# A change to a kernel

A Trainium2 kernel in Tile for eight cores. Each change is traced through the code before it is run; then its result is given, and at the end why.

## The inputs

From the reference program:

~~~python
kernel_name = 'mk_flamingo_gated_d2_seqx_r4_5016f5'
~~~

The reference program's inputs, by name, type and shape, before any split over the cores:

~~~text
x: bfloat16 [8, 256, 512]
ctx_2048: bfloat16 [8, 256, 512]
g_xattn: bfloat16 [2]
g_ffn: bfloat16 [2]
L0_xattn_Wh: bfloat16 [4, 128, 128]
L0_xattn_wg_w: bfloat16 [512, 512]
L0_xattn_wo_w: bfloat16 [512, 512]
L0_xattn_gn_gamma: bfloat16 [512]
L0_xattn_gn_beta: bfloat16 [512]
L0_ffn_W_up: bfloat16 [512, 512]
L0_ffn_W_down: bfloat16 [512, 512]
L0_ffn_W_gate: bfloat16 [8, 512]
L0_ffn_W_expert: bfloat16 [512, 512]
L1_ffn_w_gate: bfloat16 [512, 64]
L1_ffn_w_shared_up: bfloat16 [512, 256]
L1_ffn_w_shared_down: bfloat16 [128, 512]
L1_ffn_w_up: bfloat16 [64, 512, 128]
L1_ffn_w_down: bfloat16 [64, 64, 512]
~~~

## The kernel

This version passes the check below.

~~~python
from contextlib import ExitStack
import ml_dtypes
import numpy as np
import concourse.bass as bass
from concourse import mybir
BF = mybir.dt.bfloat16
HF = mybir.dt.float16
F32 = mybir.dt.float32
ALU = mybir.AluOpType
ACT = mybir.ActivationFunctionType
AX = mybir.AxisListType
NC8 = [list(range(8))]
D = 512
NE = 64
NPAIR = 33
GUARD_ENGINES = (mybir.EngineType.PE, mybir.EngineType.Activation, mybir.EngineType.DVE)
NWARM = 60
SC = float(1.0 / np.sqrt(32.0))
def input_shard_spec():
    return {"x": (None, ("core_a", "core_b", "hbm"), None)}
def _tables():
    S, H = 256, 4
    gam = 1.0 - 2.0 ** (-5.0 - np.arange(H, dtype=np.float64))
    idx = np.arange(S, dtype=np.float64)
    expo = idx[None, :] - idx[:, None]
    Dm = np.where(expo[None] <= 0, gam[:, None, None] ** expo[None], 0.0)
    Dn = Dm / np.sqrt(Dm.sum(-1))[:, None, :]
    Dn = Dn / np.sqrt(128.0)
    dn = np.zeros((8, 128, 256), np.float32)
    for c in range(8):
        dn[c] = Dn[:, 32 * c : 32 * c + 32, :].reshape(128, 256)
    pre = np.zeros((8, 4, 2, 8, 256), np.float32)
    b = np.arange(8)
    for c in range(8):
        for half in range(2):
            bp = 4 * half + np.arange(4)
            for R in range(8):
                m = (bp[:, None] < b[None, :]) | ((bp[:, None] == b[None, :]) & (R < c))
                pre[c, :, half, R, :] = np.repeat(m.astype(np.float32), 32, axis=1)
    p = np.arange(128)
    tri = ((p[:, None] < p[None, :]) & (p[:, None] // 32 == p[None, :] // 32)).astype(np.float32)
    bind = (p[:, None] // 32 == np.arange(4)[None, :]).astype(np.float32)
    return dn, pre, tri, bind
def kernel(tc, ins, outs):
    nc = tc.nc
    V, S, G, PE, SY = nc.vector, nc.scalar, nc.gpsimd, nc.tensor, nc.sync
    dn, pre, tri, bind = _tables()
    bf = ml_dtypes.bfloat16
    dn_d = nc.inline_tensor(dn, name="dn_tab")
    pre_d = nc.inline_tensor(pre.astype(bf), name="pre_tab")
    cst_d = nc.inline_tensor(np.concatenate([np.eye(128, dtype=np.float32), tri, bind], axis=1).astype(bf), name="cst_tab")
    idh_d = nc.inline_tensor(np.eye(128, dtype=np.float16), name="idh_tab")
    pid = nc.sync.partition_id()
    S.preload_act_table_set("exp_and_others")
    with ExitStack() as st:
        pool = st.enter_context(tc.sbuf_pool(name="sb", bufs=1))
        work = st.enter_context(tc.sbuf_pool(name="wk", bufs=2))
        ps = st.enter_context(tc.psum_pool(name="ps", bufs=2))
        psu = st.enter_context(tc.psum_pool(name="psu", bufs=4))
        acc = st.enter_context(tc.psum_pool(name="acc", bufs=1))
        dram = st.enter_context(tc.tile_pool(name="dr", bufs=1, space=bass.MemoryType.DRAM))
        stA = st.enter_context(ExitStack())
        pa_ = stA.enter_context(tc.sbuf_pool(name="sba", bufs=1))
        small = [False]
        nbank = [0]
        def bank(dt=F32, n=512, name="bk"):
            nbank[0] += 1
            if small[0] or nbank[0] % 3 == 0:
                return ps.tile([128, n], dt, name=name, tag="bk")
            return psu.tile([128, n], dt, name=name, tag="up")
        def big_bank(name):
            return psu.tile([128, 512], F32, name=name, tag="up")
        def evac2(out, in_, n):
            V.tensor_copy(out[:, 0 : n // 2], in_[:, 0 : n // 2])
            S.copy(out[:, n // 2 : n], in_[:, n // 2 : n])
        warm = pa_.tile([128, D], BF, name="warm")
        V.memset(warm[:], 0.0)
        def warm_up(n, cols=256):
            pw_ = acc.tile([128, D], F32, name="pwarm", tag="y1")
            for _ in range(n):
                PE.matmul(out=pw_[:, 0:cols], lhsT=warm[:, 0:128], rhs=warm[:, 0:cols], start=True, stop=True)
        cst = pool.tile([128, 260], BF, name="cst")
        idh = pool.tile([128, 128], HF, name="idh")
        xb = pa_.tile([128, 2, D], BF, name="xb")
        ctx = pa_.tile([128, 16, D], BF, name="ctx")
        wh = pa_.tile([128, 4, 128], BF, name="wh")
        wg = pa_.tile([128, 4, D], BF, name="wg")
        wo = pa_.tile([128, 4, D], BF, name="wo")
        wup = pa_.tile([128, 4, D], BF, name="wup")
        wdn = pa_.tile([128, 4, D], BF, name="wdn")
        wex = pa_.tile([128, 4, D], BF, name="wex")
        wgt = pa_.tile([8, D], BF, name="wgt")
        cown = pool.tile([128, 2, D], BF, name="cown")
        dnm = pa_.tile([128, 256], F32, name="dnm")
        prem = pool.tile([4, 2, 8, 256], BF, name="prem")
        gam = pa_.tile([128, D], BF, name="gam")
        bet = pa_.tile([128, D], BF, name="bet")
        gates = pool.tile([128, 4], BF, name="gates")
        wgate1 = pool.tile([128, 4, NE], BF, name="wgate1")
        wsu = pool.tile([128, 4, 256], BF, name="wsu")
        wup1 = pool.tile([128, NE, 4, 128], BF, name="wup1")
        def ktile(w):
            return w[:, :].rearrange("(k p) d -> p k d", p=128)
        def bcast(v, n):
            return v[:].rearrange("(o n) -> o n", o=1).to_broadcast([128, n])
        SY.dma_start(out=xb[:], in_=ins["x"][:, :, :].rearrange("b j d -> (b j) d").rearrange("(t p) d -> p t d", p=128))
        SY.dma_start(out=idh[:], in_=idh_d[:, :])
        SY.dma_start(out=cst[:], in_=cst_d[:, :])
        SY.dma_start(out=wh[:], in_=ins["L0_xattn_Wh"][:, :, :].rearrange("h d e -> d h e"))
        cf = ins["ctx_2048"][:, :, :].rearrange("b s d -> (b s) d").rearrange("(q p) d -> p q d", p=128)
        for i in range(4):
            SY.dma_start(out=ctx[:, 4 * i : 4 * i + 4, :], in_=cf[:, 4 * i : 4 * i + 4, :])
        SY.dma_start(out=dnm[:], in_=dn_d[bass.ds(pid, 1), :, :].rearrange("o p t -> (o p) t"))
        SY.dma_start(out=wg[:], in_=ktile(ins["L0_xattn_wg_w"]))
        SY.dma_start(out=gam[:], in_=bcast(ins["L0_xattn_gn_gamma"], D))
        SY.dma_start(out=bet[:], in_=bcast(ins["L0_xattn_gn_beta"], D))
        SY.dma_start(out=gates[:, 0:2], in_=bcast(ins["g_xattn"], 2))
        SY.dma_start(out=gates[:, 2:4], in_=bcast(ins["g_ffn"], 2))
        SY.dma_start(out=wo[:], in_=ktile(ins["L0_xattn_wo_w"]))
        SY.dma_start(out=wup[:], in_=ktile(ins["L0_ffn_W_up"]))
        SY.dma_start(out=wdn[:], in_=ktile(ins["L0_ffn_W_down"]))
        SY.dma_start(out=wex[:], in_=ktile(ins["L0_ffn_W_expert"]))
        SY.dma_start(out=wgt[:], in_=ins["L0_ffn_W_gate"][:, :])
        for T in range(2):
            SY.dma_start(out=cown[:, T, :], in_=ins["ctx_2048"][4 * T : 4 * T + 4, bass.ds(pid * 32, 32), :])
        SY.dma_start(out=wgate1[:], in_=ins["L1_ffn_w_gate"][:, :].rearrange("(p k) e -> p k e", k=4))
        SY.dma_start(out=prem[:], in_=pre_d[bass.ds(pid, 1), :, :, :, :].rearrange("o b h r t -> (o b) h r t"))
        SY.dma_start(out=wsu[:], in_=ins["L1_ffn_w_shared_up"][:, :].rearrange("(p k) e -> p k e", k=4))
        upv = ins["L1_ffn_w_up"][:, :, :].rearrange("e (p k) h -> p e k h", k=4)
        for i in range(8):
            SY.dma_start(out=wup1[:, 8 * i : 8 * i + 8, :, :], in_=upv[:, 8 * i : 8 * i + 8, :, :])
        ident = cst[:, 0:128]
        trim = cst[:, 128:256]
        bindm = cst[:, 256:260]
        nhalf = pool.tile([128, 2], F32, name="nhalf")
        G.memset(nhalf[:], -0.5)
        one4 = pool.tile([4, 1], BF, name="one4")
        G.memset(one4[:], 1.0)
        warm_up(14)
        def ln_stats(src, eps, name):
            st6 = work.tile([128, 6], F32, name=name + "s")
            mv = work.tile([128, 2], F32, name=name + "m")
            rs = work.tile([128, 1], F32, name=name + "r")
            V.bn_stats(out=st6[:], in_=src)
            V.bn_aggr(out=mv[:], in_=st6[:])
            V.tensor_scalar(out=rs[:], in0=mv[:, 1:2], scalar1=eps, scalar2=None, op0=ALU.add)
            G.tensor_tensor(out=rs[:], in0=rs[:], in1=nhalf[:, 0:1], op=ALU.pow)
            return mv, rs
        def layernorm(src, out, name):
            mv, rs = ln_stats(src, 1e-5, name)
            V.tensor_scalar(out=out, in0=src, scalar1=mv[:, 0:1], scalar2=rs[:], op0=ALU.subtract, op1=ALU.mult)
        def transpose_tile(src, dst, strided=False, name="ptt"):
            pt = bank(HF, 1024, name)
            for k in range(4):
                a = src[:, k::4] if strided else src[:, k * 128 : (k + 1) * 128]
                PE.transpose(out=pt[:, k * 128 : k * 128 + 128], in_=a, identity=idh[:])
            evac2(dst.rearrange("p k t -> p (k t)"), pt, 512)
        xf = pa_.tile([128, 2, D], F32, name="xf")
        xT1 = pa_.tile([128, 2, 4, 128], HF, name="xT1")
        for T in range(2):
            xn1 = work.tile([128, D], HF, name="xn")
            layernorm(xb[:, T, :], xn1[:], "l1")
            transpose_tile(xn1, xT1[:, T])
        G.tensor_copy(xf[:], xb[:])
        pw = bank(BF, 1024, "pw")
        whT = pa_.tile([128, 4, 128], BF, name="whT")
        for h in range(4):
            PE.transpose(out=pw[:, h * 128 : h * 128 + 128], in_=wh[:, h, :], identity=ident)
        evac2(whT[:].rearrange("p h e -> p (h e)"), pw, 512)
        pm = bank()
        mh = pa_.tile([128, 4, 128], BF, name="mh")
        for h in range(4):
            PE.matmul(out=pm[:, h * 128 : h * 128 + 128], lhsT=whT[:, h, :], rhs=whT[:, h, :], start=True, stop=True)
        evac2(mh[:].rearrange("p h e -> p (h e)"), pm, 512)
        qT = pa_.tile([128, 4, 256], BF, name="qT")
        for T in range(2):
            pq = bank()
            for h in range(4):
                PE.matmul(out=pq[:, h * 128 : h * 128 + 128], lhsT=mh[:, h, :], rhs=xT1[:, T, h, :], start=True, stop=True)
            V.tensor_copy(qT[:, 0:2, T * 128 : T * 128 + 128], pq[:, 0:256].rearrange("p (h t) -> p h t", h=2))
            S.copy(qT[:, 2:4, T * 128 : T * 128 + 128], pq[:, 256:512].rearrange("p (h t) -> p h t", h=2))
        ctxT = pa_.tile([128, 4, 8, 256], BF, name="ctxT")
        psc = acc.tile([128, 256], F32, name="psc", tag="y0")
        def scores(b):
            for h in range(4):
                PE.matmul(
                    out=psc[32 * h : 32 * h + 32, :], lhsT=qT[:, h, b * 32 : b * 32 + 32], rhs=ctxT[:, h, b, :],
                    start=b == 0, stop=b == 7, tile_position=(0, 32 * h),
                )
        for b in range(8):
            pt = bank(BF, 1024, "ptc")
            for h in range(4):
                for th in range(2):
                    PE.transpose(
                        out=pt[:, h * 256 + th * 128 : h * 256 + th * 128 + 128],
                        in_=ctx[:, 2 * b + th, h * 128 : h * 128 + 128], identity=ident,
                    )
            V.tensor_copy(ctxT[:, 0:2, b, :], pt[:, 0:512].rearrange("p (h t) -> p h t", h=2))
            S.copy(ctxT[:, 2:4, b, :], pt[:, 512:1024].rearrange("p (h t) -> p h t", h=2))
            if b:
                scores(b - 1)
        scores(7)
        am = pa_.tile([128, 256], F32, name="am")
        am1 = pa_.tile([128, 256], F32, name="am1")
        ab = pa_.tile([128, 256], BF, name="ab")
        V.tensor_tensor(out=am[:], in0=psc[:], in1=dnm[:], op=ALU.mult)
        V.tensor_scalar(out=am1[:], in0=am[:], scalar1=1.0, scalar2=None, op0=ALU.max)
        V.scalar_tensor_tensor(out=ab[:], in0=am[:], scalar=-1.0, in1=am1[:], op0=ALU.mult, op1=ALU.max)
        Wg_ = pa_.tile([128, 2, D], HF, name="Wg_")
        Wb_ = pa_.tile([128, 2, D], HF, name="Wb_")
        for T in range(2):
            pg = bank()
            for k in range(4):
                PE.matmul(out=pg[:], lhsT=xT1[:, T, k, :], rhs=wg[:, k, :], start=k == 0, stop=k == 3)
            wr = work.tile([128, D], HF, name="wr")
            S.activation(out=wr[:], in_=pg[:], func=ACT.Relu)
            V.tensor_tensor(out=Wg_[:, T, :], in0=wr[:], in1=gam[:], op=ALU.mult)
            V.tensor_tensor(out=Wb_[:, T, :], in0=wr[:], in1=bet[:], op=ALU.mult)
        pa = bank(BF, 1024, "pa")
        for th in range(2):
            PE.transpose(out=pa[:, th * 128 : th * 128 + 128], in_=ab[:, th * 128 : th * 128 + 128], identity=ident)
        aT = pa_.tile([128, 2, 128], BF, name="aT")
        evac2(aT[:].rearrange("p a b -> p (a b)"), pa, 256)
        oT = pa_.tile([128, 2, 4, 128], BF, name="oT")
        for T in range(2):
            po = bank()
            for h in range(4):
                for b in range(4):
                    for th in range(2):
                        PE.matmul(
                            out=po[:, h * 128 + b * 32 : h * 128 + b * 32 + 32],
                            lhsT=ctx[:, 2 * (4 * T + b) + th, h * 128 : h * 128 + 128], rhs=aT[:, th, h * 32 : h * 32 + 32],
                            start=th == 0, stop=th == 1,
                        )
            evac2(oT[:, T].rearrange("p h t -> p (h t)"), po, 512)
        wupT = pa_.tile([128, 4, D], BF, name="wupT")
        wdnT = pa_.tile([128, 4, D], BF, name="wdnT")
        for src, dst in ((wup, wupT), (wdn, wdnT)):
            for kk in range(2):
                pt = bank(BF, 1024, "ptw")
                for k2 in range(2):
                    for o in range(4):
                        PE.transpose(
                            out=pt[:, k2 * 512 + o * 128 : k2 * 512 + o * 128 + 128],
                            in_=src[:, o, (2 * kk + k2) * 128 : (2 * kk + k2) * 128 + 128], identity=ident,
                        )
                evac2(dst[:, 2 * kk : 2 * kk + 2, :].rearrange("p k o -> p (k o)"), pt, 1024)
        wgtT = pa_.tile([128, 4, 8], BF, name="wgtT")
        pt = bank(BF, 1024, "ptg")
        for k in range(4):
            PE.transpose(out=pt[:, k * 8 : k * 8 + 8], in_=wgt[:, k * 128 : k * 128 + 128], identity=ident[0:8, 0:8])
        S.copy(wgtT[:].rearrange("p k e -> p (k e)"), pt[:, 0:32])
        v1 = pool.tile([128, 4, 8, 33], BF, name="v1")
        G.memset(v1[:, :, :, 32:33], 1.0)
        pt = bank(BF, 1024, "ptv")
        for k in range(4):
            for T in range(2):
                PE.transpose(out=pt[:, k * 256 + T * 128 : k * 256 + T * 128 + 128], in_=cown[:, T, k * 128 : k * 128 + 128], identity=ident)
        for k in range(4):
            S.copy(v1[:, k, :, 0:32], pt[:, k * 256 : k * 256 + 256].rearrange("p (g c) -> p g c", g=8))
        kmax = pool.tile([4, 2], F32, name="kmax")
        for T in range(2):
            sq = work.tile([128, D], BF, name="sq")
            G.tensor_tensor(out=sq[:], in0=cown[:, T, :], in1=cown[:, T, :], op=ALU.mult)
            pn = bank()
            PE.matmul(out=pn[0:4, :], lhsT=bindm, rhs=sq[:], start=True, stop=True)
            V.reduce_max(out=kmax[:, T : T + 1], in_=pn[0:4, :], axis=AX.X)
        tg = pool.tile([128, 4], F32, name="tg")
        V.tensor_scalar(out=tg[:], in0=gates[:], scalar1=2.0, scalar2=80.0, op0=ALU.mult, op1=ALU.min)
        S.activation(out=tg[:], in_=tg[:], func=ACT.Exp)
        V.tensor_scalar(out=tg[:], in0=tg[:], scalar1=1.0, scalar2=None, op0=ALU.add)
        V.reciprocal(out=tg[:], in_=tg[:])
        V.tensor_scalar(out=tg[:], in0=tg[:], scalar1=-2.0, scalar2=1.0, op0=ALU.mult, op1=ALU.add)
        wyT = pa_.tile([128, 2, 4, 128], HF, name="wyT")
        x1 = pa_.tile([128, 2, D], F32, name="x1")
        pOs = []
        for T in range(2):
            pO = bank()
            pOs.append(pO)
            for h in range(4):
                PE.matmul(out=pO[:, h * 128 : h * 128 + 128], lhsT=oT[:, T, h, :], rhs=wh[:, h, :], start=True, stop=True)
        wys = []
        for T in range(2):
            mvo, rso = ln_stats(pOs[T][:], 1e-3, "lo")
            nmr = work.tile([128, 1], F32, name="nmr")
            V.scalar_tensor_tensor(out=nmr[:], in0=mvo[:, 0:1], scalar=-1.0, in1=rso[:], op0=ALU.mult, op1=ALU.mult)
            z = work.tile([128, D], HF, name="z")
            S.activation(out=z[:], in_=pOs[T][:], func=ACT.Identity, scale=rso[:], bias=nmr[:])
            wy = work.tile([128, D], HF, name="xn")
            V.tensor_tensor(out=z[:], in0=z[:], in1=Wg_[:, T, :], op=ALU.mult)
            V.tensor_tensor(out=wy[:], in0=z[:], in1=Wb_[:, T, :], op=ALU.add)
            wys.append(wy)
        for T in range(2):
            transpose_tile(wys[T], wyT[:, T])
        for T in range(2):
            p_ = bank()
            for k in range(4):
                PE.matmul(out=p_[:], lhsT=wyT[:, T, k, :], rhs=wo[:, k, :], start=k == 0, stop=k == 3)
            V.scalar_tensor_tensor(out=x1[:, T, :], in0=p_[:], scalar=tg[:, 0:1], in1=xf[:, T, :], op0=ALU.mult, op1=ALU.add)
        xT2 = pa_.tile([128, 2, 4, 128], HF, name="xT2")
        uT = pa_.tile([128, 2, 4, 128], HF, name="uT")
        x2 = pool.tile([128, 2, D], F32, name="x2")
        qb = pool.tile([128, 2, D], HF, name="qb")
        for T in range(2):
            xn2 = work.tile([128, D], HF, name="xn")
            layernorm(x1[:, T, :], xn2[:], "l2")
            transpose_tile(xn2, xT2[:, T])
        def ffn(T):
            pl = bank()
            for k in range(4):
                PE.matmul(out=pl[:, 0:8], lhsT=xT2[:, T, k, :], rhs=wgtT[:, k, :], start=k == 0, stop=k == 3)
            t8 = work.tile([128, 8], F32, name="t8")
            V.max(out=t8[:], in_=pl[:, 0:8])
            e2 = work.tile([128, 1], F32, name="e2")
            V.tensor_tensor(out=e2[:], in0=t8[:, 1:2], in1=t8[:, 0:1], op=ALU.subtract)
            S.activation(out=e2[:], in_=e2[:], func=ACT.Exp)
            r1 = work.tile([128, 1], F32, name="r1")
            V.tensor_scalar(out=r1[:], in0=e2[:], scalar1=1.0, scalar2=None, op0=ALU.add)
            V.reciprocal(out=r1[:], in_=r1[:])
            rw = work.tile([128, 1], F32, name="rw")
            V.scalar_tensor_tensor(out=rw[:], in0=e2[:], scalar=r1[:], in1=r1[:], op0=ALU.mult, op1=ALU.add)
            V.tensor_tensor(out=rw[:], in0=rw[:], in1=tg[:, 2:3], op=ALU.mult)
            pu = bank()
            for o in range(4):
                for k in range(4):
                    PE.matmul(out=pu[:, o * 128 : o * 128 + 128], lhsT=wupT[:, k, o * 128 : o * 128 + 128], rhs=xT2[:, T, k, :], start=k == 0, stop=k == 3)
            pe_ = bank()
            for k in range(4):
                PE.matmul(out=pe_[:], lhsT=xT2[:, T, k, :], rhs=wex[:, k, :], start=k == 0, stop=k == 3)
            ud = uT[:, T].rearrange("p k t -> p (k t)")
            V.tensor_scalar(out=ud[:, 0:256], in0=pu[:, 0:256], scalar1=0.0, scalar2=None, op0=ALU.max)
            S.activation(out=ud[:, 256:512], in_=pu[:, 256:512], func=ACT.Relu)
            V.scalar_tensor_tensor(out=x1[:, T, :], in0=pe_[:], scalar=rw[:], in1=x1[:, T, :], op0=ALU.mult, op1=ALU.add)
            pd = bank()
            for k in range(4):
                PE.matmul(out=pd[:], lhsT=uT[:, T, k, :], rhs=wdnT[:, k, :], start=k == 0, stop=k == 3)
            V.scalar_tensor_tensor(out=x2[:, T, :], in0=pd[:], scalar=tg[:, 2:3], in1=x1[:, T, :], op0=ALU.mult, op1=ALU.add)
            layernorm(x2[:, T, :], qb[:, T, :], "l3")
        ffn(0)
        ffn(1)
        warm_up(NWARM)
        small[0] = True
        stA.close()
        pb_ = st.enter_context(tc.sbuf_pool(name="sbb", bufs=1, reuse_waits="tile"))
        wdn1 = pb_.tile([128, NPAIR, D], BF, name="wdn1")
        SY.dma_start(out=wdn1[:, 32, :], in_=ins["L1_ffn_w_shared_down"][:, :])
        dnv = ins["L1_ffn_w_down"][:, :, :].rearrange("(j e2) h d -> (e2 h) j d", e2=2)
        for i in range(4):
            SY.dma_start(out=wdn1[:, 8 * i : 8 * i + 8, :], in_=dnv[:, 8 * i : 8 * i + 8, :])
        rT = pb_.tile([128, 2, 4, 128], HF, name="rT")
        x3 = pb_.tile([128, 2, D], F32, name="x3")
        xT4 = pb_.tile([128, 2, 4, 128], HF, name="xT4")
        every = [pb_.tile([4, 8, NE], BF, name="every%d" % T) for T in range(2)]
        gt = [pb_.tile([128, 32, 128], BF, name="gt%d" % T) for T in range(2)]
        hT = [pb_.tile([128, NPAIR, 128], BF, name="hT%d" % T) for T in range(2)]
        flags = pool.tile([1, 2], mybir.dt.int32, name="flags")
        def score_bound(T):
            sq = work.tile([128, D], BF, name="sq")
            V.tensor_tensor(out=sq[:], in0=qb[:, T, :], in1=qb[:, T, :], op=ALU.mult)
            pn = bank()
            PE.matmul(out=pn[0:4, :], lhsT=bindm, rhs=sq[:], start=True, stop=True)
            qm = work.tile([4, 2], F32, name="qm")
            V.reduce_max(out=qm[:, 0:1], in_=pn[0:4, :], axis=AX.X)
            pr_ = work.tile([4, 1], BF, name="prd")
            V.tensor_tensor(out=pr_[:], in0=qm[:, 0:1], in1=kmax[:, T : T + 1], op=ALU.mult)
            pf = bank()
            PE.matmul(out=pf[0:1, 0:1], lhsT=pr_[:], rhs=one4[:], start=True, stop=True)
            V.tensor_scalar(out=flags[:, T : T + 1], in0=pf[0:1, 0:1], scalar1=4900.0 * 32.0, scalar2=None, op0=ALU.is_gt)
        def normalise(T, pr):
            for i in range(2):
                prv = pr[i][:, 0:264].rearrange("p (m c) -> p m c", c=33)
                rc = work.tile([128, 8], F32, name="rc")
                V.reciprocal(out=rc[:], in_=prv[:, :, 32])
                V.tensor_tensor(
                    out=rT[:, T, 2 * i : 2 * i + 2, :].rearrange("p m (g c) -> p (m g) c", c=32), in0=prv[:, :, 0:32],
                    in1=rc[:].rearrange("p (m o) -> p m o", o=1).to_broadcast([128, 8, 32]), op=ALU.mult,
                )
        def pr_banks():
            return [acc.tile([128, 512], F32, name="pr%d" % i, tag="y%d" % i) for i in range(2)]
        def scoresT(T, g4, nt, nmb=None, pk=None):
            sl = slice(32 * g4, 32 * g4 + 32)
            if pk is None:
                pk = big_bank("pk")
            PE.matmul(out=pk[:], lhsT=cown[sl, T, nt * 128 : nt * 128 + 128], rhs=qb[sl, T, :], start=True, stop=nmb is None, tile_position=(32 * g4, 0))
            if nmb is not None:
                for mt in range(4):
                    PE.matmul(out=pk[:, mt * 128 : mt * 128 + 128], lhsT=nmb[:, mt, :], rhs=ident, start=False, stop=mt == 3)
            return pk
        def weighted(T, g4, pT, pr):
            for mt in range(4):
                o = (mt % 2) * 132 + g4 * 33
                for nt in range(4):
                    PE.matmul(out=pr[mt // 2][:, o : o + 33], lhsT=pT[:, nt, mt * 128 : mt * 128 + 128], rhs=v1[:, nt, 4 * T + g4, :], start=nt == 0, stop=nt == 3)
        def attend_true_max(T):
            pr = pr_banks()
            pq = bank()
            nmb = pb_.tile([128, 4, 128], BF, name="nmb", bufs=1)
            pT = pb_.tile([128, 4, D], BF, name="pTs", bufs=1)
            mx = work.tile([128, 1], F32, name="mx", bufs=1)
            for g4 in range(4):
                sl = slice(32 * g4, 32 * g4 + 32)
                for mt in range(4):
                    PE.matmul(out=pq[:], lhsT=qb[sl, T, mt * 128 : mt * 128 + 128], rhs=cown[sl, T, :], start=True, stop=True, tile_position=(32 * g4, 0))
                    V.reduce_max(out=mx[:], in_=pq[:], axis=AX.X)
                    V.tensor_scalar(out=mx[:], in0=mx[:], scalar1=-1.0, scalar2=None, op0=ALU.mult)
                    V.tensor_copy(nmb[:, mt, :], mx[:].to_broadcast([128, 128]))
                for nt in range(4):
                    pk = scoresT(T, g4, nt, nmb, pq)
                    S.activation(out=pT[:, nt, :], in_=pk[:], func=ACT.Exp, scale=SC)
                weighted(T, g4, pT, pr)
            normalise(T, pr)
        def guard(T):
            rv = nc.values_load(flags[0:1, T : T + 1], engines=GUARD_ENGINES, min_val=0, max_val=1)
            with tc.If(rv > 0):
                attend_true_max(T)
        class Attend:
            AHEAD = 4
            def __init__(self, T):
                self.T, self.pr, self.pk, self.pT, self.n, self.issued, self.ready = T, None, {}, None, 0, 0, []
            def issue(self, upto):
                while self.issued < min(upto, 16):
                    self.pk[self.issued] = scoresT(self.T, self.issued // 4, self.issued % 4)
                    self.issued += 1
            def weigh(self):
                if self.pr is None:
                    self.pr = pr_banks()
                for g4, pT in self.ready:
                    weighted(self.T, g4, pT, self.pr)
                self.ready = []
            def run(self, upto):
                while self.n < upto:
                    i = self.n
                    if i % 4 == 0:
                        self.pT = work.tile([128, 4, D], BF, name="pT")
                    self.issue(i + 1)
                    S.activation(out=self.pT[:, i % 4, :], in_=self.pk.pop(i)[:], func=ACT.Exp, scale=SC)
                    self.issue(i + 1 + self.AHEAD)
                    self.n += 1
                    if self.n % 4 == 0:
                        self.ready.append((i // 4, self.pT))
                    if self.pr is not None or upto == 16:
                        self.weigh()
                if upto == 16:
                    normalise(self.T, self.pr)
        def after_attention(T):
            pt = bank(HF, 1024, "ptr")
            for mt in range(4):
                PE.transpose(out=pt[:, mt * 128 : mt * 128 + 128], in_=rT[:, T, mt, :], identity=idh[:])
            V.scalar_tensor_tensor(out=x3[:, T, :], in0=pt[:, 0:512], scalar=tg[:, 1:2], in1=x2[:, T, :], op0=ALU.mult, op1=ALU.add)
            xn4 = work.tile([128, D], HF, name="xn")
            layernorm(x3[:, T, :], xn4[:], "l4")
            transpose_tile(xn4, xT4[:, T], strided=True)
        def routing(T):
            pl = bank()
            for k in range(4):
                PE.matmul(out=pl[:, 0:NE], lhsT=xT4[:, T, k, :], rhs=wgate1[:, k, :], start=k == 0, stop=k == 3)
            lgt = work.tile([128, NE], F32, name="lgt")
            V.tensor_copy(lgt[:], pl[:, 0:NE])
            m8 = work.tile([128, 8], F32, name="m8")
            sel = work.tile([128, NE], BF, name="sel")
            V.max(out=m8[:], in_=lgt[:])
            V.tensor_scalar(out=sel[:], in0=lgt[:], scalar1=m8[:, 5:6], scalar2=None, op0=ALU.is_ge)
            pc = bank()
            PE.matmul(out=pc[0:4, 0:NE], lhsT=bindm, rhs=sel[:], start=True, stop=True)
            cnt = work.tile([4, NE], BF, name="cnt")
            V.tensor_copy(cnt[:], pc[0:4, 0:NE])
            with tc.collective(replica_groups=NC8, shared_outs=[every[T][:]], sems=1) as cc:
                (recv,) = cc.sems
                cc.remote_dma_broadcast_einops(every[T][:], cnt[:], remote_sem=recv, repeat="R p f -> S p R f")
                cc.wait_inc(recv, 16, acquire=[every[T][:]])
            sg = work.tile([128, NE], F32, name="sg")
            if T == 0:
                S.activation(out=sg[:], in_=lgt[:], func=ACT.Exp, scale=-1.0)
                V.tensor_scalar(out=sg[:], in0=sg[:], scalar1=1.0, scalar2=None, op0=ALU.add)
                V.reciprocal(out=sg[:], in_=sg[:])
                V.tensor_tensor(out=sg[:], in0=sg[:], in1=sel[:], op=ALU.mult)
            else:
                S.activation(out=sg[:], in_=lgt[:], func=ACT.Tanh, scale=0.5)
                V.scalar_tensor_tensor(out=sg[:], in0=sg[:], scalar=1.0, in1=sel[:], op0=ALU.add, op1=ALU.mult)
            sw = work.tile([128, 1], F32, name="sw")
            V.reduce_sum(out=sw[:], in_=sg[:], axis=AX.X)
            V.reciprocal(out=sw[:], in_=sw[:])
            V.tensor_scalar(out=sg[:], in0=sg[:], scalar1=sw[:], scalar2=None, op0=ALU.mult)
            return sel, sg
        def routing_b(T, sel, sg):
            pp = bank()
            PE.matmul(out=pp[:, 0:NE], lhsT=trim, rhs=sel[:], start=True, stop=False)
            for half in range(T + 1):
                for R in range(8):
                    PE.matmul(
                        out=pp[:, 0:NE], lhsT=prem[:, half, R, T * 128 : T * 128 + 128], rhs=every[half][:, R, :],
                        start=False, stop=half == T and R == 7,
                    )
            wt = work.tile([128, NE], BF, name="wt")
            V.scalar_tensor_tensor(out=wt[:], in0=pp[:, 0:NE], scalar=256.0, in1=sg[:], op0=ALU.is_lt, op1=ALU.mult)
            pt = bank(BF, 1024, "ptw2")
            PE.transpose(out=pt[0:NE, 0:128], in_=wt[:], identity=ident)
            wT = work.tile([NE, 128], BF, name="wT")
            V.tensor_copy(wT[:], pt[0:NE, 0:128])
            wTd = dram.tile([NE, 128], BF, name="wTd%d" % T)
            SY.dma_start(out=wTd[:], in_=wT[:])
            wTv = wTd[:].rearrange("(j e2) t -> e2 j t", e2=2)
            for q in range(2):
                for e2_ in range(2):
                    SY.dma_start(
                        out=gt[T][64 * e2_ : 64 * e2_ + 64, 16 * q : 16 * q + 16, :],
                        in_=wTv[e2_ : e2_ + 1, 16 * q : 16 * q + 16, :].to_broadcast([64, 16, 128]),
                    )
        def gated(T, hs, g_, v_, lo, n):
            sgt = work.tile([128, 512], BF, name="sgt")
            S.activation(out=sgt[lo, 0:n], in_=g_, func=ACT.Silu)
            V.tensor_tensor(out=hs, in0=sgt[lo, 0:n], in1=v_, op=ALU.mult)
        def up_shared(T):
            pu = big_bank("pu")
            for half in range(2):
                for k in range(4):
                    PE.matmul(out=pu[:, half * 128 : half * 128 + 128], lhsT=wsu[:, k, 128 * half : 128 * half + 128], rhs=xT4[:, T, k, :], start=k == 0, stop=k == 3)
            gated(T, hT[T][:, 32, :], pu[:, 128:256], pu[:, 0:128], slice(0, 128), 128)
        def up_block(T, jj):
            hs = hT[T][:, 4 * jj : 4 * jj + 4, :].rearrange("p j t -> p (j t)")
            for par in range(2):
                lo = slice(64 * par, 64 * par + 64)
                pu = big_bank("pu")
                for a in range(4):
                    e = 2 * (4 * jj + a) + par
                    for k in range(4):
                        PE.matmul(out=pu[:, a * 128 : a * 128 + 128], lhsT=wup1[:, e, k, :], rhs=xT4[:, T, k, :], start=k == 0, stop=k == 3)
                gated(T, hs[lo, :], pu[0:64, :], pu[64:128, :], lo, 512)
        def gate_block(T, jj):
            hs = hT[T][:, 4 * jj : 4 * jj + 4, :].rearrange("p j t -> p (j t)")
            G.tensor_tensor(out=hs, in0=hs, in1=gt[T][:, 4 * jj : 4 * jj + 4, :].rearrange("p j t -> p (j t)"), op=ALU.mult)
        ov = outs[0][:, :, :].rearrange("(t b) (r j) d -> t b j r d", t=2, r=8)
        def moe_down(T, cuts):
            py = acc.tile([128, D], F32, name="py", tag="y%d" % T)
            order = [32] + list(range(32))
            for c0, c1 in cuts:
                for n_, j in enumerate(order):
                    PE.matmul(out=py[:, c0:c1], lhsT=hT[T][:, j, :], rhs=wdn1[:, j, c0:c1], start=n_ == 0, stop=n_ == 32)
                w_ = c1 - c0
                yo = pb_.tile([128, w_], BF, name="yo%d_%d" % (T, c0))
                fin = pb_.tile([128, 8, w_], BF, name="fin%d_%d" % (T, c0))
                V.scalar_tensor_tensor(out=yo[:], in0=py[:, c0:c1], scalar=tg[:, 3:4], in1=x3[:, T, c0:c1], op0=ALU.mult, op1=ALU.add)
                with tc.collective(replica_groups=NC8, shared_outs=[fin[:]], sems=1) as cc:
                    (recv,) = cc.sems
                    cc.remote_dma_broadcast_einops(fin[:], yo[:], remote_sem=recv, repeat="R p f -> S p R f")
                    cc.wait_inc(recv, 16, acquire=[fin[:]])
                for b in range(4):
                    (SY, S)[b % 2].dma_start(out=ov[T, b, :, :, c0:c1], in_=fin[32 * b : 32 * b + 32, :, :])
        a0, a1 = Attend(0), Attend(1)
        a0.run(8)
        score_bound(0)
        score_bound(1)
        a0.run(16)
        a1.run(4)
        guard(0)
        after_attention(0)
        a1.run(16)
        ra = [routing(0)]
        guard(1)
        after_attention(1)
        ra.append(routing(1))
        up_shared(0)
        for jj in range(8):
            up_block(0, jj)
            if jj == 2:
                routing_b(0, *ra[0])
            if jj == 5:
                routing_b(1, *ra[1])
            if jj >= 3:
                gate_block(0, jj - 3)
        for jj in range(5, 8):
            gate_block(0, jj)
        moe_down(0, [(0, D)])
        up_shared(1)
        for jj in range(8):
            up_block(1, jj)
            gate_block(1, jj)
        moe_down(1, [(0, D // 2), (D // 2, D)])
~~~

## The check

Each version is built for the chip and then run in the instruction-level simulator with its race detector on. The run must end, and the outputs must be finite and agree with the reference within bounds. A version can fail by a data race, a semaphore race, a deadlock, NaN or inf, wrong values, a read of memory that it has not written, or a refusal by the build. The simulator fills memory that was never written with NaN and refuses most reads of bytes that still belong to an earlier tile. Tile gives a tile its slot at its first write; tiles of one tag take their slots in the order in which the code first writes them, while other ready work may be reordered; a deadlock over slots is found when the kernel is built. The race detector takes semaphore waits and drains, with what follows from them, as order. Queue order serves between TensorE's matmuls and transposes, except in the row-tile case below; on another engine it does not order a compute instruction's write after an earlier compute instruction's read, whatever the distance. It also counts as data races, when nothing orders them, two engines on one PSUM bank and 32-partition quadrant, reads included; two matmuls from different row tiles of one tiling mode into one bank and quadrant; and two Pool instructions in which different Q7 cores both read or both write the same 16 partitions, the cores being counted from each operand's start partition. A wait on an engine's compute instruction covers its earlier compute instructions. Most reads of SBUF or PSUM bytes last written under another tensor's name are refused, padding included.

## Change 1, to the kernel above

~~~diff
--- before.py
+++ after.py
@@ -14,7 +14,6 @@
 NE = 64
 NPAIR = 33
 GUARD_ENGINES = (mybir.EngineType.PE, mybir.EngineType.Activation, mybir.EngineType.DVE)
-NWARM = 60
 SC = float(1.0 / np.sqrt(32.0))
 def input_shard_spec():
     return {"x": (None, ("core_a", "core_b", "hbm"), None)}
@@ -75,10 +74,11 @@
             S.copy(out[:, n // 2 : n], in_[:, n // 2 : n])
         warm = pa_.tile([128, D], BF, name="warm")
         V.memset(warm[:], 0.0)
-        def warm_up(n, cols=256):
-            pw_ = acc.tile([128, D], F32, name="pwarm", tag="y1")
+        def warm_up(n, src=None, out=None):
+            src = warm[:] if src is None else src
+            out = acc.tile([128, D], F32, name="pwarm", tag="y1")[:] if out is None else out
             for _ in range(n):
-                PE.matmul(out=pw_[:, 0:cols], lhsT=warm[:, 0:128], rhs=warm[:, 0:cols], start=True, stop=True)
+                PE.matmul(out=out, lhsT=warm[:, 0:128], rhs=src, start=True, stop=True)
         cst = pool.tile([128, 260], BF, name="cst")
         idh = pool.tile([128, 128], HF, name="idh")
         xb = pa_.tile([128, 2, D], BF, name="xb")
@@ -136,7 +136,7 @@
         G.memset(nhalf[:], -0.5)
         one4 = pool.tile([4, 1], BF, name="one4")
         G.memset(one4[:], 1.0)
-        warm_up(14)
+        warm_up(9)
         def ln_stats(src, eps, name):
             st6 = work.tile([128, 6], F32, name=name + "s")
             mv = work.tile([128, 2], F32, name=name + "m")
@@ -161,6 +161,7 @@
             xn1 = work.tile([128, D], HF, name="xn")
             layernorm(xb[:, T, :], xn1[:], "l1")
             transpose_tile(xn1, xT1[:, T])
+            warm_up(3, xT1[:, T].rearrange("p k t -> p (k t)"))
         G.tensor_copy(xf[:], xb[:])
         pw = bank(BF, 1024, "pw")
         whT = pa_.tile([128, 4, 128], BF, name="whT")
@@ -233,6 +234,20 @@
                             start=th == 0, stop=th == 1,
                         )
             evac2(oT[:, T].rearrange("p h t -> p (h t)"), po, 512)
+        tg = pool.tile([128, 4], F32, name="tg")
+        V.tensor_scalar(out=tg[:], in0=gates[:], scalar1=2.0, scalar2=80.0, op0=ALU.mult, op1=ALU.min)
+        S.activation(out=tg[:], in_=tg[:], func=ACT.Exp)
+        V.tensor_scalar(out=tg[:], in0=tg[:], scalar1=1.0, scalar2=None, op0=ALU.add)
+        V.reciprocal(out=tg[:], in_=tg[:])
+        V.tensor_scalar(out=tg[:], in0=tg[:], scalar1=-2.0, scalar2=1.0, op0=ALU.mult, op1=ALU.add)
+        wyT = pa_.tile([128, 2, 4, 128], HF, name="wyT")
+        x1 = pa_.tile([128, 2, D], F32, name="x1")
+        pOs = []
+        for T in range(2):
+            pO = bank()
+            pOs.append(pO)
+            for h in range(4):
+                PE.matmul(out=pO[:, h * 128 : h * 128 + 128], lhsT=oT[:, T, h, :], rhs=wh[:, h, :], start=True, stop=True)
         wupT = pa_.tile([128, 4, D], BF, name="wupT")
         wdnT = pa_.tile([128, 4, D], BF, name="wdnT")
         for src, dst in ((wup, wupT), (wdn, wdnT)):
@@ -258,27 +273,6 @@
                 PE.transpose(out=pt[:, k * 256 + T * 128 : k * 256 + T * 128 + 128], in_=cown[:, T, k * 128 : k * 128 + 128], identity=ident)
         for k in range(4):
             S.copy(v1[:, k, :, 0:32], pt[:, k * 256 : k * 256 + 256].rearrange("p (g c) -> p g c", g=8))
-        kmax = pool.tile([4, 2], F32, name="kmax")
-        for T in range(2):
-            sq = work.tile([128, D], BF, name="sq")
-            G.tensor_tensor(out=sq[:], in0=cown[:, T, :], in1=cown[:, T, :], op=ALU.mult)
-            pn = bank()
-            PE.matmul(out=pn[0:4, :], lhsT=bindm, rhs=sq[:], start=True, stop=True)
-            V.reduce_max(out=kmax[:, T : T + 1], in_=pn[0:4, :], axis=AX.X)
-        tg = pool.tile([128, 4], F32, name="tg")
-        V.tensor_scalar(out=tg[:], in0=gates[:], scalar1=2.0, scalar2=80.0, op0=ALU.mult, op1=ALU.min)
-        S.activation(out=tg[:], in_=tg[:], func=ACT.Exp)
-        V.tensor_scalar(out=tg[:], in0=tg[:], scalar1=1.0, scalar2=None, op0=ALU.add)
-        V.reciprocal(out=tg[:], in_=tg[:])
-        V.tensor_scalar(out=tg[:], in0=tg[:], scalar1=-2.0, scalar2=1.0, op0=ALU.mult, op1=ALU.add)
-        wyT = pa_.tile([128, 2, 4, 128], HF, name="wyT")
-        x1 = pa_.tile([128, 2, D], F32, name="x1")
-        pOs = []
-        for T in range(2):
-            pO = bank()
-            pOs.append(pO)
-            for h in range(4):
-                PE.matmul(out=pO[:, h * 128 : h * 128 + 128], lhsT=oT[:, T, h, :], rhs=wh[:, h, :], start=True, stop=True)
         wys = []
         for T in range(2):
             mvo, rso = ln_stats(pOs[T][:], 1e-3, "lo")
@@ -297,6 +291,7 @@
             for k in range(4):
                 PE.matmul(out=p_[:], lhsT=wyT[:, T, k, :], rhs=wo[:, k, :], start=k == 0, stop=k == 3)
             V.scalar_tensor_tensor(out=x1[:, T, :], in0=p_[:], scalar=tg[:, 0:1], in1=xf[:, T, :], op0=ALU.mult, op1=ALU.add)
+            warm_up(5, wyT[:, T].rearrange("p k t -> p (k t)"))
         xT2 = pa_.tile([128, 2, 4, 128], HF, name="xT2")
         uT = pa_.tile([128, 2, 4, 128], HF, name="uT")
         x2 = pool.tile([128, 2, D], F32, name="x2")
@@ -338,7 +333,13 @@
             layernorm(x2[:, T, :], qb[:, T, :], "l3")
         ffn(0)
         ffn(1)
-        warm_up(NWARM)
+        kmax = pool.tile([4, 2], F32, name="kmax")
+        for T in range(2):
+            sq = work.tile([128, D], BF, name="sq")
+            G.tensor_tensor(out=sq[:], in0=cown[:, T, :], in1=cown[:, T, :], op=ALU.mult)
+            pn = bank()
+            PE.matmul(out=pn[0:4, :], lhsT=bindm, rhs=sq[:], start=True, stop=True)
+            V.reduce_max(out=kmax[:, T : T + 1], in_=pn[0:4, :], axis=AX.X)
         small[0] = True
         stA.close()
         pb_ = st.enter_context(tc.sbuf_pool(name="sbb", bufs=1, reuse_waits="tile"))
@@ -381,6 +382,7 @@
             sl = slice(32 * g4, 32 * g4 + 32)
             if pk is None:
                 pk = big_bank("pk")
+                warm_up(1, qb[:, T, 0:192], pk[:, 0:192])
             PE.matmul(out=pk[:], lhsT=cown[sl, T, nt * 128 : nt * 128 + 128], rhs=qb[sl, T, :], start=True, stop=nmb is None, tile_position=(32 * g4, 0))
             if nmb is not None:
                 for mt in range(4):
~~~

### Trace

**Step 1. Hunks in order.**
1. `NWARM` is deleted.
2. `warm_up` takes `src` and `out`. It defaults to `warm[:]` (512 columns) and an `acc` tile of tag `y1`. The stationary operand is always `warm[:, 0:128]`.
3. The first call becomes `warm_up(9)`.
4. `warm_up(3, xT1[:, T])` is added per T, tag `y1`.
5. `tg`, `wyT`, `x1` and the two `pO` banks move before the `wup`/`wdn` transposes.
6. `kmax`, the old `tg` block and the old `pO` block leave their place.
7. `warm_up(5, wyT[:, T])` is added after each `x1`.
8. `warm_up(NWARM)` goes; the `kmax` block lands after `ffn(1)`, before `stA.close()`.
9. `scoresT` gains `warm_up(1, qb[:, T, 0:192], pk[:, 0:192])` when `pk` is fresh.

**Step 2. Shapes of the early warm-ups.** The output is [128, 512] fp32 = 2048 bytes, one bank. `xT1[:, T]` flattens to [128, 512] fp16 against a bf16 stationary operand. The same mix already occurs in `lhsT=mh[:, h, :], rhs=xT1[:, T, h, :]`. `xT1[:, T]` is written by `evac2` in the preceding `transpose_tile`, and `wyT[:, T]` likewise before its call. Nothing reads `pwarm`, and every matmul there starts afresh. The operands are legal and written under their own names.

**Step 3. Does tag `y1` jam?** Its one slot goes to `pwarm` tiles in sequence, all from TensorE, then to `pr1`, then `py`. Each `pwarm` is released after its own matmuls, which need only `warm` and a finished `xT1` or `wyT`. No `pwarm` waits on a later holder. `psc` sits on `y0`. The slot chain runs on.

**Step 4. Can holding the two `pO` banks early starve the transposes?** Counting `nbank`: 1, 2 for the first transposes, 3 `pw`, 4 `pm`, 5 and 6 `pq`, 7 to 14 `ptc`, 15 and 16 `pg`, 17 `pa`, 18 and 19 `po`, 20 and 21 `pO`. So `pO` for T=0 is on `up` (four slots) and for T=1 on `bk` (two slots). Next come 22, 23, 24, 25 `ptw`, 26 `ptg`, 27 `ptv`. On `bk`, 24 and 27 share the free slot: 27 follows 24's `evac2`. On `up`, 22, 23, 25, 26 use three free slots, each with its own evacuation. Slots come from a free pool, so 27 need not have 21's. Even `ptv` depends only on `cown` and `ident`. Two held banks out of six leave enough.

**Step 5. Moved `tg`.** `gates` is loaded by two DMAs long before; `tg` is a single tile in `pool`. Its readers (`x1`, `ffn`, later blocks) all come afterwards. `x1` and `wyT` are still first written after their tile calls. No read has moved ahead of its writer.

**Step 6. Moved `kmax`.** It reads `cown` and `bindm`, both in `pool`, and writes `sq` in `work` and `kmax` in `pool`. Its reader is `score_bound`, traced later. The `sq` tag alternates over two slots: two from `kmax`, then two from `score_bound`, in code order. The GpSimd multiply touches SBUF only; the PSUM maximum is on VectorE. `pn` is matmul-written in rows 0 to 3 and only those are read. The block is complete before its use.

**Step 7. The new matmul in `scoresT`: the bank.** First call, `Attend(0).issue(1)`: `pk` on `up`, zero-stationary matmul into columns 0:192 with all 128 rows, then the K=32 matmul at `tile_position=(0, 0)` with `start=True` over 512 columns. Call 5 uses row tile 32, call 16 row tile 96. Does the pair count as different row tiles? The first uses the full 128-row mode, the other a 32-row tile, so they are not two row tiles of one tiling mode; on TensorE queue order serves. The second `start=True` clears the whole bank's `has_written` bits and overwrites, which the Trainium skill's PSUM page describes for `first_mm`. The dummy product therefore cannot reach the score. `qb` is in `pool` and written by `layernorm`, so that operand is live.

**Step 8. The new matmul in `scoresT`: the stationary operand.** Who owns the bytes of `warm[:, 0:128]` at that point? `warm = pa_.tile([128, D], BF, name="warm")` is the first tile of `pa_`, 1024 bytes per partition at the bottom of that pool. `pa_` was entered on `stA`, and `stA.close()` runs before `pb_` is opened. Every call of `scoresT` that takes a fresh `pk` (a0's sixteen and a1's sixteen) is traced after the close.

The space is reused at once: `wdn1` is the first `pb_` tile, 33 × 512 × 2 = 33792 bytes per partition, starting where `pa_` started. The DMA `wdn1[:, 0:8, :]` covers its bytes 0 to 8191, which include `warm`'s 1024. In the unchanged code the last use of `warm` was `warm_up(NWARM)`, before the close; that call is gone, and 32 uses now stand after it.

**Step 9. Could a dependency save it?** If releases were tied to every accessor, including those traced after the close, the `wdn1` DMA would wait for all 32 score matmuls, and `moe_down` reads `wdn1` only later. No printed line extends `warm`'s life this way: `reuse_waits="tile"` makes new `pb_` tiles wait for old tiles that the closed pool gave up, and `warm` was given up at the close. On that reading `wdn1` waits for `warm_up(5, ...)` at the latest, the bytes then go to `wdn1`, and the attention matmuls read `warm` where `wdn1` was last written. That read is refused even though the product is discarded. How the builder treats a tile used after its pool closes is not in the printed lines; it might also object at build.

**Step 10. Remaining uses.** `attend_true_max` passes `pq`, so it skips the warm-up. No other `pa_` tile is read after the close: `x2`, `qb`, `cown`, `v1`, `tg`, `idh` and `cst` are all in `pool`.

**Step 11. Forecast.** Steps 2 to 7 leave no fault in the early warm-ups, the moved blocks or the banks. The deciding fault is the read of `warm` after `stA.close()`, on bytes that `wdn1` takes over. The first to be met should be a refused read of memory belonging to another tile; a build refusal or a slot cycle from the same cause ranks behind, and a pass would need the late reads to prolong the tile.

Verdict before the run: it reads memory that it has not written, or goes out of bounds (chance of passing: 8 in 100).

### Result

The version deadlocked.

~~~text
concourse.bass_interp.DeadlockException: Deadlock detected!
Tile pT_1326 (needed by I-1327, InstActivation from kernel.py::438) is waiting for a slot of tag 'pT' (without tag= or offset=, a tile's tag is its name) of pool 'wk' (bufs=2); all of that tag's slots are held by pT_1275, pT_975.
Tile pk_1328 (needed by I-1329, InstMatmult from kernel.py::81) is waiting for a slot of tag 'up' of pool 'psu' (bufs=4); all of that tag's slots are held by pk_1277, pk_1299, pk_1303, pk_1307.
If the tiles on a line above must be live at the same time, raise bufs= for their tag or give some of them another tag.
Core 0, ins I-793, BassTilePoolBoundary (release boundary of pool sba) from kernel.py::344 deadlocked waiting for instruction I-1329, InstMatmult from kernel.py::81 to complete in instruction I-793
Core 0, ins I-793, BassTilePoolBoundary (release boundary of pool sba) from kernel.py::344 deadlocked waiting for instruction I-1333, InstMatmult from kernel.py::81 to complete in instruction I-793
Core 0, ins I-793, BassTilePoolBoundary (release boundary of pool sba) from kernel.py::344 deadlocked waiting for instruction I-2585, BassTileRelease from test.py::544 to start in instruction I-793
Core 0, ins I-794, BassTilePoolBoundary (alloc boundary of pool sbb) from kernel.py::345 deadlocked waiting for instruction I-793, BassTilePoolBoundary (release boundary of pool sba) from kernel.py::344 to start in instruction I-794
Core 0, ins I-798, InstDMACopy from kernel.py::347 deadlocked waiting for instruction I-794, BassTilePoolBoundary (alloc boundary of pool sbb) from kernel.py::345 to complete in instruction I-798
Core 0, ins I-799, InstDMACopy from kernel.py::350 deadlocked waiting for instruction I-794, BassTilePoolBoundary (alloc boundary of pool sbb) from kernel.py::345 to complete in instruction I-799
Core 0, ins I-800, InstDMACopy from kernels/tile_ow
~~~

## Trying a fix

Step 8 found the late reads of `warm`. I-793, the release boundary of `sba`, waits for the warm-up matmuls I-1329 and I-1333; I-1329 needs `pk_1328`, whose `up` slots are held. The repair needs a stationary operand outside `pa_`: `ident` costs no bytes.

~~~diff
--- before.py
+++ after.py
@@ -383,5 +383,5 @@
             if pk is None:
                 pk = big_bank("pk")
-                warm_up(1, qb[:, T, 0:192], pk[:, 0:192])
+                PE.matmul(out=pk[:, 0:192], lhsT=ident, rhs=qb[:, T, 0:192], start=True, stop=True)
             PE.matmul(out=pk[:], lhsT=cown[sl, T, nt * 128 : nt * 128 + 128], rhs=qb[sl, T, :], start=True, stop=nmb is None, tile_position=(32 * g4, 0))
             if nmb is not None:
~~~

`ident` is a view of `cst` in `pool`, so no traced instruction after `stA.close()` touches a `pa_` tile and the release boundary depends on earlier work alone. The product is now a finite copy of `qb` instead of zero, but the score matmul with `start=True` overwrites all of it. No SBUF or PSUM space is added. A smaller risk is a hidden objection to the full-array matmul before a row-tiled one in the same bank, or to the moved blocks. Chance of passing: 88 in 100.

The patched version passed the check.

The pass confirms that the 32 late reads of `warm` were the fault and that the full-array matmul and the moved blocks raise no second one; the patched version was not run on a chip. The patch cures the fault: it keeps the added matmul, which now depends on the early load of `cst` in place of `warm`. It gives up only the zero stationary operand, since `ident` puts a copy of `qb` where the score then overwrites it. The early warm-ups and the moved blocks were not run alone.

## Why change 1 failed

The release boundary of a closed pool waits for every use of its tiles, those traced after the close included; the message shows this. Before the change, the last read of `warm`, in `warm_up(NWARM)`, came before `stA.close()`.

The printed code gives the likely way from the late reads back to that boundary:
- `normalise(0, ...)` writes `rT`, a tile of `sbb`, so it waits for the boundary.
- Until it has read them, a0's `pr` tiles hold the single slots `y0` and `y1`. The `pr` tiles of `guard(0)` and then of a1 wait behind them.
- a1's `weighted` matmuls therefore cannot run, and its first two `pT` tiles keep both slots.
- The third blocks the activation at i=8. `issue` has by then sent twelve scores, and indices 8 to 11 hold all four `up` slots.
- Index 12 gets no slot, so its warm-up matmul, which the boundary awaits, cannot start.

On a chip nothing of this arises, because the build stops first.

On a chip. The build stops while the instructions are being ordered, so no program exists and nothing reaches a chip.

The trace in hindsight. Steps 8 and 10 found the cause, the use of `warm` after `stA.close()`. Step 9 raised the right possibility, that releases wait for every accessor, then dropped it with "No printed line extends `warm`'s life this way". The message refutes that, and with it step 8's "The space is reused at once": the `wdn1` DMAs I-798 and I-799 are still waiting for I-794.

Step 9 also followed only `wdn1`, which `moe_down` reads later, as if a wait for all score matmuls would be harmless. It did not follow `rT`, written in `normalise`. Step 3 did not set a0's `pr` tiles against the next ones on `y0` and `y1`, so its "The slot chain runs on" is false for this version. Running `a1.run(16)` to i=8, with two `pT` slots, four `up` slots and `AHEAD = 4`, shows that the late matmuls cannot all finish before `normalise(0, ...)`. Step 11 ranked this slot cycle behind a refused read. The bank counts of step 4 hold, and the patched version passes with the matmul order that step 7 accepted.

To carry over. When a change adds a use of a tile after its pool has been closed, take the pool's release as waiting for that use. Then check whether the use needs, through its operands or through slots of `bufs`-limited tags, any work that writes tiles of the pool opened in its place.
